# A change to a kernel

A Trainium2 kernel in Tile for eight cores. Each change is traced through the code before it is run; then its result is given, and at the end why.

## The inputs

From the reference program:

~~~python
kernel_name = 'mk_hybrid_d1_jaxref_r8_0e1078'
~~~

The reference program's inputs, by name, type and shape, before any split over the cores:

~~~text
L0_attn_a_x: bfloat16 [16, 256, 128]
L0_attn_a_Wqkv: bfloat16 [384, 128]
L0_attn_a_bqkv: bfloat16 [384]
L0_attn_a_Wproj: bfloat16 [128, 128]
L0_attn_a_bproj: bfloat16 [128]
L0_attn_a_qn_w: bfloat16 [8]
L0_attn_a_kn_w: bfloat16 [8]
L0_attn_b_Wq: bfloat16 [128, 128]
L0_attn_b_Wk: bfloat16 [128, 128]
L0_attn_b_Wv: bfloat16 [128, 128]
L0_attn_b_Wo: bfloat16 [128, 128]
L0_attn_b_lambda_q1: bfloat16 [8]
L0_attn_b_lambda_k1: bfloat16 [8]
L0_attn_b_lambda_q2: bfloat16 [8]
L0_attn_b_lambda_k2: bfloat16 [8]
L0_ffn_gate_w: bfloat16 [8, 128]
L0_ffn_w1: bfloat16 [8, 128, 128]
L0_ffn_w2: bfloat16 [8, 128, 128]
L0_ffn_w3: bfloat16 [8, 128, 128]
L0_ffn_w1s: bfloat16 [1, 128, 128]
L0_ffn_w2s: bfloat16 [1, 128, 128]
L0_ffn_w3s: bfloat16 [1, 128, 128]
~~~

## The kernel

This version passes the check below. Parts that the changes do not touch are left out, as marked.

~~~python
import contextlib
import heapq
import math
import numpy as np
import ml_dtypes
from concourse import mybir
import concourse.bass as bass
F32 = mybir.dt.float32
BF16 = mybir.dt.bfloat16
AF = mybir.ActivationFunctionType
OP = mybir.AluOpType
AX = mybir.AxisListType
LAMBDA_INIT = 0.8 - 0.6 * math.exp(-0.3 * 1)
P = 128
def input_shard_spec():
    return {"L0_attn_a_x": (("core_a", "core_b", "hbm"), None, None)}
def _rope_tables():
    T, d = 256, 8
    inv_freq = 1.0 / 10000.0 ** (np.arange(0, d, 2, dtype=np.float64) / d)
    pos = np.arange(T, dtype=np.float64)
    freqs = np.repeat(pos[:, None] * inv_freq[None, :], 2, axis=-1)
    sv = (np.arange(0, d, 2, dtype=np.float64) + 0.4 * d) / (1.4 * d)
    power = (pos - T // 2) / 512.0
    scale = sv[None, :] ** power[:, None]
    scale = np.concatenate([scale, scale], axis=-1)
    sc = d ** -0.5
    cq, sq = np.cos(freqs) * scale * sc, np.sin(freqs) * scale * sc
    ck, sk = np.cos(freqs) / scale, np.sin(freqs) / scale
    tile = lambda a: np.tile(a.T, (16, 1))
    c = np.concatenate([tile(cq), tile(ck)], axis=1)
    s = np.concatenate([tile(sq), tile(sk)], axis=1)
    return np.concatenate([c, s], axis=1).astype(np.float32)
def bc_(ap, dim, n):
    sh = list(ap.shape)
    sh[dim] = n
    return ap.broadcast_to(sh)
def dv(n):
    return 0.067 + 0.00104 * n
def dv2(n):
    return 0.068 + 0.00052 * n
def ac(n, sbuf=False, aps=0):
    return (0.093 if sbuf else 0.051) + 0.000833 * n + 0.093 * aps
def pe(n):
    return 0.0006 * n
ALPHA = 1.0
N_WARM, WARM0 = 75, 0.4
SLOTS = {"h": 8, "S": 3, "pv": 1, "E": 10}
REC_LO, REC_HI = math.exp(-60.0), math.exp(60.0)
LAT = {"T": 0.195, "A": 0.17, "D": 0.15, "P": 0.15}
SAME = {"T": 0.0, "A": 0.143, "D": 0.127, "P": 0.106}
STAGE = [""]
PRIO = {"prep_a1": -20.0}
class PT:
    def __init__(self, pool, tag, shape, dt, name, takes=None):
        self.pool, self.tag, self.shape, self.dt, self.name = pool, tag, shape, dt, name
        self.tile = None
        self.takes = takes or (tag,)
        self.users = []
    def __call__(self):
        if self.tile is None:
            self.tile = self.pool.tile(self.shape, self.dt, name=self.name, tag=self.tag)
        return self.tile[:]
class Graph:
    def __init__(self, slots):
        self.ops, self.writers, self.slots = [], {}, slots
    def __call__(self, engs, fn, r=(), w=(), t0=0.0, bias=0.0):
        if isinstance(engs, tuple):
            engs = [engs]
        i = len(self.ops)
        preds = set()
        for k in r:
            preds.update(self.writers[k])
        for k in w:
            self.writers.setdefault(k, [])
            if isinstance(k, PT):
                preds.update(x for x in self.writers[k] if self.ops[x]["engs"][0][0] != engs[0][0])
            self.writers[k].append(i)
        for k in set(r) | set(w):
            if isinstance(k, PT):
                k.users.append(i)
        self.ops.append(dict(engs=engs, fn=fn, preds=preds, t0=t0, bias=bias, stage=STAGE[0], pts=[k for k in dict.fromkeys(list(r) + list(w)) if isinstance(k, PT)]))
        return i
    def schedule(self):
        ops = self.ops
        n = len(ops)
        succ = [[] for _ in range(n)]
        for i, o in enumerate(ops):
            for p in o["preds"]:
                succ[p].append(i)
        bl = [0.0] * n
        for i in range(n - 1, -1, -1):
# ... lines 92 to 100 left out
        order = []
# ... lines 102 to 177 left out
        self.makespan = max(tt + dict(ops[i]["engs"])[e] for tt, i, e in order)
        return order
def kernel(tc, ins, outs):
    nc = tc.nc
    out = outs[0]
    ident_d = nc.inline_tensor(np.eye(P).astype(ml_dtypes.bfloat16), name="ident_c")
    rope_d = nc.inline_tensor(_rope_tables(), name="rope_c")
    m4 = np.repeat((np.arange(P)[:, None] // 8 % 4 == np.arange(4)[None, :]).astype(np.float32), P, axis=1)
    mask_d = nc.inline_tensor(m4.astype(ml_dtypes.bfloat16), name="mask_c")
    V = {"D": nc.vector, "P": nc.gpsimd}
    with contextlib.ExitStack() as stack, tc.sbuf_pool(name="const", bufs=1) as cp, \
         tc.sbuf_pool(name="pexp", bufs=10) as pp, \
         tc.psum_pool(name="ph", bufs=SLOTS["h"]) as ph:
        every = [cp.tile([P, 8, P], BF16, name=f"every{i}") for i in range(4)]
        every_m = [cp.tile([P, 8, P], BF16, name=f"every_m{i}") for i in range(4)]
        mine_m = [cp.tile([P, P], BF16, name=f"mine_m{i}") for i in range(4)]
        okall = cp.tile([P, 8, 1], F32, name="okall")
        mine = [cp.tile([P, P], BF16, name=f"mine{i}") for i in range(4)]
        cc = stack.enter_context(tc.collective(replica_groups=[list(range(8))], shared_outs=[e[:] for e in every + every_m] + [okall[:]], sems=9))
        xb = cp.tile([P, 4, P], BF16, name="xb")
        ident = cp.tile([P, P], BF16, name="ident")
        mask = cp.tile([P, 4, P], BF16, name="mask")
        wqkv_r = cp.tile([P, 3, P], BF16, name="wqkv_r")
        wsq_r = cp.tile([P, 5, P], BF16, name="wsq_r")
        gate_r = cp.tile([8, P], BF16, name="gate_r")
        w1 = cp.tile([P, 9, P], BF16, name="w1")
        w3 = cp.tile([P, 9, P], BF16, name="w3")
        w2 = cp.tile([P, 9, P], BF16, name="w2")
        brow = cp.tile([P, 384], BF16, name="brow")
        bpb = cp.tile([P, P], BF16, name="bpb")
        nw = cp.tile([P, 2], BF16, name="nw")
        lam4 = cp.tile([P, 4, 8], BF16, name="lam4")
        rope = cp.tile([P, 2, 512], F32, name="rope")
        nc.scalar.preload_act_table_set("natural_log_exp_and_others")
        x = ins["L0_attn_a_x"]
        kM = {(k, b): cp.tile([P, 4, 256], BF16, name=f"kM{k}{b}") for k in "ab" for b in range(2)}
        for b in range(2):
            nc.gpsimd.memset(kM["a", b][:], 0.0)
        zeros = cp.tile([P, P], BF16, name="zeros")
        nc.vector.memset(zeros[:], 0.0)
        nc.vector.memset(brow[:], 0.0)
        nc.sync.dma_start(out=xb[:, 0:2], in_=x[0].rearrange("(t p) d -> p t d", p=P))
        nc.scalar.dma_start(out=wqkv_r[:], in_=ins["L0_attn_a_Wqkv"].rearrange("(g p) d -> p g d", p=P))
        nc.sync.dma_start(out=ident[:], in_=ident_d[:, :])
        nc.scalar.dma_start(out=brow[0:1, :], in_=ins["L0_attn_a_bqkv"][:].unsqueeze(0))
        nc.sync.dma_start(out=xb[:, 2:4], in_=x[1].rearrange("(t p) d -> p t d", p=P))
        for i, k in enumerate(("qn_w", "kn_w")):
            nc.scalar.dma_start(out=nw[:, i:i + 1], in_=ins["L0_attn_a_" + k][:].partition_broadcast(16).unsqueeze(2))
        nc.sync.dma_start(out=mask[:], in_=mask_d.rearrange("p (h q) -> p h q", h=4))
        nc.sync.dma_start(out=wsq_r[:, 0], in_=ins["L0_attn_a_Wproj"][:, :])
        nc.sync.dma_start(out=gate_r[:], in_=ins["L0_ffn_gate_w"][:, :])
        nc.gpsimd.dma_start(out=bpb[:], in_=ins["L0_attn_a_bproj"][:].partition_broadcast(P))
        nc.sync.dma_start(out=w1[:, 8:9], in_=ins["L0_ffn_w1s"].rearrange("e i o -> i e o"))
        nc.sync.dma_start(out=w3[:, 8:9], in_=ins["L0_ffn_w3s"].rearrange("e i o -> i e o"))
        nc.sync.dma_start(out=w1[:, 0:8], in_=ins["L0_ffn_w1"].rearrange("e i o -> i e o"))
        nc.sync.dma_start(out=w3[:, 0:8], in_=ins["L0_ffn_w3"].rearrange("e i o -> i e o"))
        nc.sync.dma_start(out=w2[:, 8:9], in_=ins["L0_ffn_w2s"].rearrange("e i o -> i e o"))
        nc.sync.dma_start(out=w2[:, 0:8], in_=ins["L0_ffn_w2"].rearrange("e i o -> i e o"))
        for i, k in enumerate(("Wq", "Wk", "Wv", "Wo")):
            nc.sync.dma_start(out=wsq_r[:, 1 + i], in_=ins["L0_attn_b_" + k][:, :])
        for i, k in enumerate(("q1", "k1", "q2", "k2")):
            nc.gpsimd.dma_start(out=lam4[:, i], in_=ins["L0_attn_b_lambda_" + k][:].partition_broadcast(P))
        nc.sync.dma_start(out=rope[:], in_=rope_d.rearrange("p (a b) -> p a b", a=2))
        ARR = dict(x0=2.4, ident=2.8, wqkv=2.6, brow=3.2, nw=4.5, mask=4.2, x1=3.2, wproj=6.0, gate=6.0, bpb=6.0, w1s=7.0, w1=8.0, w3=9.0, w2=11.0, wb=12.0, lam=9.0, rope=13.0)
        eps5 = cp.tile([P, 1], F32, name="eps5")
        eps6 = cp.tile([P, 1], F32, name="eps6")
        nc.vector.memset(eps5[:], 1e-5)
        nc.vector.memset(eps6[:], 1e-6)
        ones_r = cp.tile([P, P], BF16, name="ones_r")
        nc.vector.memset(ones_r[:], 1.0)
        le0 = cp.tile([P, 1], F32, name="le0")
        mhalf = cp.tile([P, 32], F32, name="mhalf")
        nc.vector.memset(mhalf[:], -0.5)
        va = [cp.tile([P, 2, 16, 9], BF16, name=f"va{b}") for b in range(2)]
        vb = [cp.tile([P, 2, 16, 17], BF16, name=f"vb{b}") for b in range(2)]
# ... lines 253 to 258 left out
        wqkvT = cp.tile([P, 384], BF16, name="wqkvT")
        wpT = cp.tile([P, 136], BF16, name="wpT")
        wbT = cp.tile([P, 4, P], BF16, name="wbT")
        wrT = cp.tile([P, 2, P], BF16, name="wrT")
        gwq = cp.tile([P, 1], F32, name="gwq")
        lam = cp.tile([P, 1], F32, name="lam")
        xbp = cp.tile([P, 4, P], F32, name="xbp")
        x1 = [cp.tile([P, P], F32, name=f"x1_{u}") for u in range(4)]
        x2 = [cp.tile([P, P], F32, name=f"x2_{u}") for u in range(4)]
        x3 = [cp.tile([P, P], F32, name=f"x3_{u}") for u in range(4)]
        xTb = [cp.tile([P, 256], BF16, name=f"xTb{b}") for b in range(2)]
        g = Graph(SLOTS)
        BIAS = [0.0]
        seen = {}
        G = [g]
        recs = cp.tile([P, 4, 2, 16], F32, name="recs")
        ok1 = cp.tile([P, 128], BF16, name="ok1")
        ok2 = cp.tile([P, 128], BF16, name="ok2")
        onec = cp.tile([P, 1], BF16, name="onec")
        nc.vector.memset(onec[:], 1.0)
        okc = cp.tile([P, 1], F32, name="okc")
        good = cp.tile([1, 1], mybir.dt.int32, name="good")
        def op(engs, fn, r=(), w=(), t0=0.0):
            return G[0](engs, fn, r, w, t0, BIAS[0])
        def stage(name):
            BIAS[0] = PRIO.get(name, 0.0)
            STAGE[0] = name
        def T(u, shape, dt, name):
            k = (u, name)
            if k not in seen:
                seen[k] = cp.tile(shape, dt, name=name, tag=f"{name}_{u}")
            return seen[k]
        def H(shape, dt, name):
            return PT(ph, "h", shape, dt, name)
        def evac(n, dst, src, r, w):
            return op([("D", dv(n)), ("A", ac(n))], lambda e: nc.vector.tensor_copy(dst, src()) if e == "D" else nc.scalar.copy(dst, src()), r=r, w=w)
        def transpose_block(srcs, dst, r, w, t0=0.0):
            n = len(srcs)
            ps = H([P, 512], BF16, "ps_w")
            for i, s in enumerate(srcs):
                op(("T", 0.1), lambda e, i=i, s=s: nc.tensor.transpose(ps()[:, i * P:i * P + s.shape[0]], s, ident[0:s.shape[0], 0:s.shape[0]]), w=[ps], t0=t0)
            wd = (n - 1) * P + srcs[-1].shape[0]
            evac(wd, dst, lambda: ps()[:, 0:wd], [ps], w)
        def setup_a():
            transpose_block([wqkv_r[:, i] for i in range(3)], wqkvT[:], (), ["wqkvT"], ARR["ident"])
            op(("D", 0.07), lambda e: nc.vector.scalar_tensor_tensor(out=gwq[:], in0=nw[:, 0:1], scalar=8.0 ** -0.5, in1=nw[:, 1:2], op0=OP.mult, op1=OP.mult), w=["gwq"], t0=ARR["nw"] + 1.5)
        def setup_p():
            op(("P", 1.105), lambda e: nc.gpsimd.tensor_tensor(out=xbp[:], in0=xb[:], in1=bc_(bpb[:].unsqueeze(1), 1, 4), op=OP.add), w=["xbp"], t0=ARR["bpb"] + 2)
            transpose_block([wsq_r[:, 0], gate_r[:, :]], wpT[:], (), ["wpT0"], ARR["gate"] + 4)
            op(("P", 0.16), lambda e: nc.gpsimd.tensor_scalar(out=wpT[:, P:P + 8], in0=wpT[:, P:P + 8], scalar1=-1.0, scalar2=0.0, op0=OP.mult, op1=OP.add), r=["wpT0"], w=["wpT"])
        def setup_b():
            transpose_block([wsq_r[:, 1 + i] for i in range(4)], wbT[:].rearrange("p a b -> p (a b)"), (), ["wbT0"], ARR["wb"] + 6)
            op(("P", 0.257), lambda e: nc.gpsimd.tensor_scalar(out=wbT[:, 3], in0=wbT[:, 3], scalar1=1.0 - LAMBDA_INIT, scalar2=0.0, op0=OP.mult, op1=OP.add), r=["wbT0"], w=["woT"])
            src = wbT[:, 0:2].rearrange("p a (c t) -> p a c t", t=2)
            dst = wrT[:].rearrange("p a (c t) -> p a c t", t=2)
            op(("P", 0.265), lambda e: nc.gpsimd.tensor_scalar(out=dst[:, :, :, 0], in0=src[:, :, :, 1], scalar1=-1.0, scalar2=0.0, op0=OP.mult, op1=OP.add), r=["wbT0"], w=["wrT"])
            op(("P", 0.24), lambda e: nc.gpsimd.tensor_copy(dst[:, :, :, 1], src[:, :, :, 0]), r=["wbT0"], w=["wrT"])
            lp = cp.tile([P, 2, 8], F32, name="lp")
            l4 = lam4[:].rearrange("p (a c) d -> p a c d", c=2)
            ls = cp.tile([P, 2], F32, name="ls")
            l4b = cp.tile([P, 2, 4], F32, name="l4b")
            l2b = cp.tile([P, 2, 2], F32, name="l2b")
            le = cp.tile([P, 2], F32, name="le")
            op(("P", 0.17), lambda e: nc.gpsimd.tensor_tensor(out=lp[:], in0=l4[:, :, 0], in1=l4[:, :, 1], op=OP.mult), w=["lp"], t0=ARR["lam"] + 5)
            op(("P", 0.16), lambda e: nc.gpsimd.tensor_tensor(out=l4b[:], in0=lp[:, :, 0:4], in1=lp[:, :, 4:8], op=OP.add), r=["lp"], w=["l4b"])
            op(("P", 0.15), lambda e: nc.gpsimd.tensor_tensor(out=l2b[:], in0=l4b[:, :, 0:2], in1=l4b[:, :, 2:4], op=OP.add), r=["l4b"], w=["l2b"])
            op(("P", 0.15), lambda e: nc.gpsimd.tensor_tensor(out=ls[:], in0=l2b[:, :, 0], in1=l2b[:, :, 1], op=OP.add), r=["l2b"], w=["ls"])
            op(("A", 0.095), lambda e: nc.scalar.activation(le[:], ls[:], AF.Exp), r=["ls"], w=["le"])
            op(("P", 0.15), lambda e: nc.gpsimd.tensor_tensor(out=lam[:], in0=le[:, 1:2], in1=le[:, 0:1], op=OP.subtract), r=["le"], w=["lam0"])
            op(("P", 0.17), lambda e: nc.gpsimd.tensor_scalar(out=lam[:], in0=lam[:], scalar1=-LAMBDA_INIT, scalar2=None, op0=OP.add), r=["lam0"], w=["lam"])
        def ln_T(k, u, src, rk, dstT, wk):
            st = T(u, [P, 6], F32, "st")
            mv = T(u, [P, 2], F32, "mv")
            ve = T(u, [P, 1], F32, "ve")
            rs = T(u, [P, 1], F32, "rs")
            xn = T(u, [P, P], BF16, "xn")
            K = lambda s: (s, k, u)
            op(("D", 0.202), lambda e: nc.vector.bn_stats(st[:], src), r=[rk], w=[K("st")])
            op(("D", 0.075), lambda e: nc.vector.bn_aggr(mv[:], st[:]), r=[K("st")], w=[K("mv")])
            op([("D", 0.069), ("P", 0.16)], lambda e: V[e].tensor_scalar(out=ve[:], in0=mv[:, 1:2], scalar1=1e-5, scalar2=None, op0=OP.add), r=[K("mv")], w=[K("ve")])
            op(("P", 0.505), lambda e: nc.gpsimd.tensor_tensor(out=rs[:], in0=ve[:], in1=mhalf[:, 0:1], op=OP.pow), r=[K("ve")], w=[K("rs")])
            op([("D", 0.256), ("P", 0.77)], lambda e: V[e].tensor_scalar(out=xn[:], in0=src, scalar1=mv[:, 0:1], scalar2=rs[:, 0:1], op0=OP.subtract, op1=OP.mult), r=[K("rs")], w=[K("xn")])
            pt = H([P, P], BF16, "pt")
            op(("T", 0.08), lambda e: nc.tensor.transpose(pt(), xn[:], ident[:]), r=[K("xn")], w=[pt])
            evac(P, dstT, pt, [pt], [wk])
        def proj(k, u, at, rk, w, rw, resid, rr, dst, wk):
            pt = H([P, P], BF16, "pt2")
            aT = T(u, [P, P], BF16, "aT")
            op(("T", 0.08), lambda e: nc.tensor.transpose(pt(), at, ident[:]), r=[rk], w=[pt])
            evac(P, aT[:], pt, [pt], [("aT", k, u)])
            pr = H([P, P], F32, "pr")
            op(("T", 0.08), lambda e: nc.tensor.matmul(pr(), lhsT=aT[:], rhs=w, start=True, stop=True), r=[("aT", k, u), rw], w=[pr])
            op(("D", dv(P)), lambda e: nc.vector.tensor_tensor(out=dst, in0=pr(), in1=resid, op=OP.add), r=[pr, rr], w=[wk])
        def mask_q(k, u, qT, rq):
            qM = T(u, [P, 4, P], BF16, "qM")
            op([("D", 0.335), ("P", 1.15)], lambda e: V[e].tensor_tensor(out=qM[:], in0=bc_(qT.unsqueeze(1), 1, 4), in1=mask[:], op=OP.mult), r=[rq], w=[("qM", k, u)], t0=ARR["mask"])
            return qM
        def attend(k, u, b, qT, rq, v, rv, width):
# ... lines 357 to 359 left out
            for hq in range(4):
                Es = []
                for kt in range(2):
                    S = PT(ph, "h", [P, 4, P], F32, "S", ("h", "S"))
                    E = PT(pp, "E", [P, 4, P], BF16, "E")
                    op(("T", 0.3), lambda e, S=S, hq=hq, kt=kt: nc.tensor.matmul(S().rearrange("p a b -> p (a b)"), lhsT=kM[k, b][:, hq, kt * P:(kt + 1) * P], rhs=qM[:].rearrange("p a b -> p (a b)"), start=True, stop=True), r=[("qM", k, u), ("kM", k, b, hq)], w=[S])
# ... lines 366 to 373 left out
        def attend_max(k, u, b, qT, rq, v, rv, width):
# ... lines 375 to 378 left out
            for hp in range(8):
                S = H([P, 2, 256], F32, "Sm")
                E = PT(pp, "E", [P, 4, P], BF16, "E")
                ET = PT(pp, "E", [P, 4, P], BF16, "E")
                pt = H([P, 4, P], BF16, "ptm")
                nm = nmx[:, 2 * hp:2 * hp + 2]
                def body(e, S=S, E=E, ET=ET, pt=pt, nm=nm, hp=hp):
                    for i in range(2):
                        nc.tensor.matmul(S()[:, i], lhsT=qM[:, (2 * hp + i) % 4], rhs=kM[k, b][:, hp // 2], start=True, stop=True)
# ... lines 388 to 399 left out
        def prep_a(b):
# ... lines 401 to 411 left out
            K = lambda *s: s + (tg,)
            for t in range(2):
                st = T(us[t], [P, 6], F32, "st")
                op(("D", 0.202), lambda e, st=st, t=t: nc.vector.bn_stats(st[:], xb[:, us[t]]), w=[K("st", t)], t0=ARR[f"x{b}"])
                op(("D", 0.075), lambda e, st=st, t=t: nc.vector.bn_aggr(mv[:, t], st[:]), r=[K("st", t)], w=[K("mv")])
            op(("A", 0.188), lambda e: nc.scalar.activation(rsl[:], mv[:, :, 1], AF.Ln, bias=eps5[:, 0:1]), r=[K("mv")], w=[K("rsl0")])
            op(("A", 0.095), lambda e: nc.scalar.activation(rsl[:], rsl[:], AF.Exp, scale=-0.5), r=[K("rsl0")], w=[K("rsl")])
            pt0 = H([P, 256], BF16, "pt0")
            for t in range(2):
                xn = T(us[t], [P, P], BF16, "xn")
                op(("D", 0.223), lambda e, t=t, xn=xn: nc.vector.tensor_scalar(out=xn[:], in0=xb[:, us[t]], scalar1=mv[:, t, 0:1], scalar2=rsl[:, t:t + 1], op0=OP.subtract, op1=OP.mult), r=[K("rsl")], w=[K("xn", t)])
                op(("T", 0.107), lambda e, t=t, xn=xn: nc.tensor.transpose(pt0()[:, t * P:(t + 1) * P], xn[:], ident[:]), r=[K("xn", t)], w=[pt0], t0=ARR["ident"])
            op(("D", 0.198), lambda e: nc.vector.tensor_copy(xT[:], pt0()), r=[pt0], w=[K("xT")])
            if b == 0:
                setup_a()
            pqs = []
            for t in range(2):
                pq = H([P, 384], F32, "pq")
                pqs.append(pq)
                op(("T", 0.35), lambda e, pq=pq: nc.tensor.matmul(pq(), lhsT=ones_r[:], rhs=brow[:], start=True, stop=False), r=[] if b == 0 else [K("xT")], w=[pq], t0=ARR["brow"])
                op(("T", 0.35), lambda e, pq=pq, t=t: nc.tensor.matmul(pq(), lhsT=xT[:, t * P:(t + 1) * P], rhs=wqkvT[:], start=False, stop=True), r=[K("xT"), "wqkvT"], w=[pq])
                op(("A", 0.264), lambda e, pq=pq, t=t: nc.scalar.activation(sq[:, t], pq()[:, 0:256], AF.Square), r=[pq], w=[K("sq", t)])
                op(("D", 0.335), lambda e, t=t: nc.vector.tensor_reduce(out=ms[:, 32 * t:32 * t + 32], in_=sq[:, t].rearrange("p (h d) -> p h d", d=8), axis=AX.X, op=OP.add), r=[K("sq", t)], w=[K("ms", t)])
            op(("A", 0.24), lambda e: nc.scalar.activation(rs[:], ms[:], AF.Ln, scale=0.125, bias=eps6[:, 0:1]), r=[K("ms", 0), K("ms", 1)], w=[K("rs0"), "ln"])
            op(("A", 0.147), lambda e: nc.scalar.activation(rs[:], rs[:], AF.Exp, scale=-0.5), r=[K("rs0")], w=[K("rs", 0), K("rs", 1)])
            if b == 1:
                stage("table")
                op(("A", 1.38), lambda e: nc.scalar.activation(le0[:], eps5[:], AF.Tanh), r=["ln"], w=["table"])
                stage("prep_a1")
            pt = H([P, 2, 256], BF16, "ptqk")
            for t in range(2):
                op(("D", 0.335), lambda e, t=t: nc.vector.tensor_tensor(out=qk[:, t].rearrange("p (h d) -> p h d", d=8), in0=pqs[t]()[:, 0:256].rearrange("p (h d) -> p h d", d=8),
                   in1=bc_(rs[:, 32 * t:32 * t + 32].unsqueeze(2), 2, 8), op=OP.mult), r=[K("rs", t), pqs[t]], w=[K("qk", t)])
                for i in range(2):
                    op(("T", 0.107), lambda e, t=t, i=i: nc.tensor.transpose(pt()[:, i, t * P:(t + 1) * P], qk[:, t, i * P:(i + 1) * P], ident[:]), r=[K("qk", t)], w=[pt])
                op(("A", 0.158), lambda e, t=t: nc.scalar.copy(va[b][:, t, :, 0:8], pqs[t]()[:, 256:384].rearrange("p (h d) -> p h d", d=8)), r=[pqs[t]], w=[("va", b)])
            op(("D", 0.258), lambda e: nc.vector.tensor_scalar(out=qT[:], in0=pt()[:, 0], scalar1=gwq[:, 0:1], scalar2=None, op0=OP.mult), r=[pt, "gwq"], w=[("qT", "a", b)])
            op([("A", 0.264), ("D", 0.335)], lambda e: nc.scalar.copy(kT[:], pt()[:, 1]) if e == "A" else nc.vector.tensor_copy(kT[:], pt()[:, 1]), r=[pt], w=[("kT", "a", b)])
            for i in range(4):
                sl = slice(32 * i, 32 * i + 32)
                op([("D", 0.134), ("P", 0.4)], lambda e, i=i, sl=sl: V[e].tensor_copy(kM["a", b][sl, i], kT[sl, :]), r=[("kT", "a", b)], w=[("kM", "a", b, i)])
            return qT
        def ffn(k, u, xin, rx, dst, wk, tail=False):
            K = lambda *s: s + (k, u)
            xT = T(u, [P, P], BF16, "xTf")
            ln_T(k, u, xin, rx, xT[:], K("xTf"))
            gg = T(u, [P, 9, P], BF16, "g")
            th = T(u, [P, 9, P], BF16, "th")
            h3 = T(u, [P, 9, P], BF16, "h3")
            uu = T(u, [P, 9, P], BF16, "uu")
            mx = T(u, [P, 8], F32, "mx")
            ex = T(u, [P, 8], F32, "ex")
            sm = T(u, [P, 1], F32, "sm")
            mk = T(u, [P, 8], F32, "mk")
            rc = T(u, [P, 1], F32, "rc")
            sc = T(u, [P, 8], BF16, "sc")
            xe = T(u, [P, 8, P], BF16, "xe")
            lg = H([P, 8], F32, "lg")
            op(("T", 0.03), lambda e: nc.tensor.matmul(lg(), lhsT=xT[:], rhs=wpT[:, P:P + 8], start=True, stop=True), r=[K("xTf"), "wpT"], w=[lg])
            op(("D", 0.073), lambda e: nc.vector.max(mx[:], lg()), r=[lg], w=[K("mx")])
            op(("A", 0.244), lambda e: nc.scalar.activation(ex[:], lg(), AF.Exp, scale=-1.0, bias=mx[:, 7:8], accum_out=sm[:]), r=[lg, K("mx")], w=[K("ex")])
            op(("D", 0.138), lambda e: nc.vector.scalar_tensor_tensor(out=mk[:], in0=lg(), scalar=mx[:, 6:7], in1=ex[:], op0=OP.is_le, op1=OP.mult), r=[lg, K("ex")], w=[K("mk")])
            op(("D", 0.075), lambda e: nc.vector.reciprocal(rc[:], sm[:]), r=[K("ex")], w=[K("rc")])
            op(("D", 0.133), lambda e: nc.vector.tensor_scalar(out=sc[:], in0=mk[:], scalar1=rc[:, 0:1], scalar2=None, op0=OP.mult), r=[K("mk"), K("rc")], w=[K("sc")])
            def experts(e0, n, xin_of, rxe):
                hl = H([P, 512], F32, "hl")
                hv = lambda: hl()[:, 0:n * 256].rearrange("p (n a b) -> p n a b", n=n, a=2)
                sl = slice(e0, e0 + n)
                def mms(e):
                    h = hv()
                    for i in range(n):
                        nc.tensor.matmul(h[:, i, 0], lhsT=w1[:, e0 + i], rhs=xin_of(e0 + i), start=True, stop=True)
                        nc.tensor.matmul(h[:, i, 1], lhsT=w3[:, e0 + i], rhs=xin_of(e0 + i), start=True, stop=True)
                op(("T", 0.16 * n), mms, r=[rxe], w=[hl])
                op(("A", ac(P * n)), lambda e: nc.scalar.activation(th[:, sl], hv()[:, :, 0], AF.Tanh, scale=0.5), r=[hl, "table"], w=[K("th", e0)])
                op([("A", ac(P * n)), ("D", dv(P * n))], lambda e: nc.scalar.copy(h3[:, sl], hv()[:, :, 1]) if e == "A" else nc.vector.tensor_copy(h3[:, sl], hv()[:, :, 1]), r=[hl], w=[K("h3", e0)])
                op(("D", dv(P * n)), lambda e: nc.vector.scalar_tensor_tensor(out=uu[:, sl], in0=th[:, sl], scalar=1.0, in1=hv()[:, :, 0], op0=OP.add, op1=OP.mult), r=[hl, K("th", e0)], w=[K("uu", e0)])
                op([("P", 0.141 + 0.242 * n), ("D", 0.068 + 0.067 * n)], lambda e: V[e].tensor_tensor(out=gg[:, sl], in0=uu[:, sl], in1=h3[:, sl], op=OP.mult), r=[K("uu", e0), K("h3", e0)], w=[K("g")])
            experts(8, 1, lambda e: xT[:], K("xTf"))
            for ep in range(2):
                bc = H([P, 4, P], F32, "bc")
                def bcm(e, ep=ep, bc=bc):
                    for i in range(4):
                        nc.tensor.matmul(bc()[:, i], lhsT=bc_(sc[:, 4 * ep + i:4 * ep + i + 1], 1, P), rhs=ident[:], start=True, stop=True)
                op(("T", 0.32), bcm, r=[K("sc")], w=[bc])
                op(("D", 0.602), lambda e, ep=ep, bc=bc: nc.vector.tensor_tensor(out=xe[:, 4 * ep:4 * ep + 4], in0=bc(), in1=bc_(xT[:].unsqueeze(1), 1, 4), op=OP.mult), r=[bc], w=[K("xe", ep)])
            for ep in range(4):
                experts(2 * ep, 2, lambda e: xe[:, e], K("xe", ep // 2))
            y = H([P, P], F32, "y")
            def ym(e):
                for i, ee in enumerate([8, 0, 1, 2, 3, 4, 5, 6, 7]):
                    nc.tensor.matmul(y(), lhsT=gg[:, ee], rhs=w2[:, ee], start=i == 0, stop=i == 8)
            op(("T", 0.7), ym, r=[K("g")], w=[y])
            op(("D", dv(P)), lambda e: nc.vector.scalar_tensor_tensor(out=dst, in0=y(), scalar=0.5, in1=xin, op0=OP.mult, op1=OP.add), r=[y], w=[wk])
        def prep_b(b):
            xT = xTb[b]
            qT = T(f"b{b}", [P, 256], BF16, "qTb")
            ms = []
# ... lines 510 to 517 left out
                op(("D", 0.602), lambda e, pc=pc, mi=mi, i=i: nc.vector.tensor_tensor(out=mi[:], in0=pc(), in1=rope[:, i], op=OP.mult), r=[pc], w=[("m1", b, i)])
            op([("D", 0.202), ("P", 0.63)], lambda e: V[e].tensor_tensor(out=qT[:], in0=ms[0][:, 0:256], in1=ms[1][:, 0:256], op=OP.add), r=[("m1", b, 0), ("m1", b, 1)], w=[("qT", "b", b)])
            for i in range(4):
                sl = slice(32 * i, 32 * i + 32)
                op([("D", 0.202), ("P", 0.63)], lambda e, i=i, sl=sl: V[e].tensor_tensor(out=kM["b", b][sl, i], in0=ms[0][sl, 256:512], in1=ms[1][sl, 256:512], op=OP.add), r=[("m1", b, 0), ("m1", b, 1)], w=[("kM", "b", b, i)])
# ... lines 523 to 531 left out
            return qT
        def post_a(u, pv, pvv):
            rec = recs[:, u, 0]
            at = T(u, [P, P], BF16, "at")
            op(("D", 0.165), lambda e: nc.vector.reciprocal(rec, pvv()[:, :, 8]), r=[pv], w=[("rec", "a", u)])
            op(("D", 0.202), lambda e: nc.vector.tensor_tensor(out=at[:].rearrange("p (h d) -> p h d", d=8), in0=pvv()[:, :, 0:8], in1=bc_(rec.unsqueeze(2), 2, 8), op=OP.mult), r=[pv, ("rec", "a", u)], w=[("at", "a", u)])
            proj("a", u, at[:], ("at", "a", u), wpT[:, 0:P], "wpT0", xbp[:, u], "xbp", x1[u][:], ("x1", u))
        def post_b(u, pv, pvv):
# ... lines 540 to 546 left out
            K = lambda s: (s, "b", u)
            mm = m[:].rearrange("p (h c) d -> p h c d", c=2)
            op(("D", 0.165), lambda e: nc.vector.reciprocal(rec, pvv()[:, :, 16]), r=[pv], w=[K("rec")])
            op(("D", 0.335), lambda e: nc.vector.tensor_tensor(out=m[:], in0=pvv()[:, :, 0:16], in1=bc_(rec.unsqueeze(2), 2, 16), op=OP.mult), r=[pv, K("rec")], w=[K("m")])
            op([("D", 0.202), ("P", 0.4)], lambda e: V[e].tensor_tensor(out=d[:], in0=mm[:, :, 0], in1=mm[:, :, 1], op=OP.add), r=[K("m")], w=[K("d")])
            op([("D", 0.202), ("P", 0.4)], lambda e: V[e].tensor_tensor(out=sq[:], in0=d[:], in1=d[:], op=OP.mult), r=[K("d")], w=[K("sq")])
            op(("D", 0.202), lambda e: nc.vector.tensor_reduce(out=ms[:], in_=sq[:], axis=AX.X, op=OP.add), r=[K("sq")], w=[K("ms0")])
            op(("D", 0.073), lambda e: nc.vector.tensor_scalar(out=ms[:], in0=ms[:], scalar1=1.0 / 16, scalar2=1e-5, op0=OP.mult, op1=OP.add), r=[K("ms0")], w=[K("ms")])
            op(("P", 1.619), lambda e: nc.gpsimd.tensor_tensor(out=rs[:], in0=ms[:], in1=mhalf[:, 0:8], op=OP.pow), r=[K("ms")], w=[K("rs")])
            op([("D", 0.202), ("P", 0.4)], lambda e: V[e].tensor_tensor(out=at[:].rearrange("p (h d) -> p h d", d=16), in0=d[:], in1=bc_(rs[:].unsqueeze(2), 2, 16), op=OP.mult), r=[K("rs"), K("d")], w=[K("at")])
            proj("b", u, at[:], K("at"), wbT[:, 3], "woT", x2[u][:], ("x2", u), x3[u][:], ("x3", u))
        def run(att, qa, dst, send):
            for u in range(4):
                b, t = divmod(u, 2)
                qT = qa[b]
                stage(f"att_a{u}")
                pv = att("a", u, b, qT[:, t * P:(t + 1) * P], ("qT", "a", b), va[b], ("va", b), 9)
                stage(f"post_a{u}")
                post_a(u, *pv)
                stage(f"ffn_a{u}")
                ffn("a", u, x1[u][:], ("x1", u), x2[u][:], ("x2", u))
                stage(f"ln_b{u}")
                ln_T("lb", u, x2[u][:], ("x2", u), xTb[b][:, t * P:(t + 1) * P], ("xTb", u))
            qb = []
            for b in range(2):
                stage(f"prep_b{b}")
                qb.append(prep_b(b))
            for u in range(4):
                b, t = divmod(u, 2)
                stage(f"att_b{u}")
                pv = att("b", u, b, qb[b][:, t * P:(t + 1) * P], ("qT", "b", b), vb[b], ("vb", b), 17)
                stage(f"post_b{u}")
                post_b(u, *pv)
                stage(f"ffn_b{u}")
                ffn("b", u, x3[u][:], ("x3", u), dst[u][:], ("mine", u), tail=u == 3)
                send(u)
        stage("warm")
        wt = PT(ph, "h", [P, 512], F32, "warm", ("h", "pv"))
        for i in range(N_WARM):
            g(("T", 0.11), lambda e: nc.tensor.matmul(wt()[:, 0:P], lhsT=zeros[:], rhs=zeros[:], start=True, stop=True), w=[wt], t0=WARM0, bias=-1000.0)
        qa = []
        for b in range(2):
            stage(f"prep_a{b}")
            qa.append(prep_a(b))
        stage("setup_p")
        setup_p()
        stage("setup_b")
        setup_b()
        def send(u):
            op(("P", 0.1), lambda e: cc.remote_dma_broadcast_einops(every[u][:], mine[u][:], remote_sem=cc.sems[u], repeat="R p f -> S p R f"), r=[("mine", u)])
        run(attend, qa, mine, send)
        stage("flag")
        rv = recs[:].rearrange("p a b c -> p (a b c)")
        kr = [("rec", "a", u) for u in range(4)] + [("rec", "b", u) for u in range(4)]
        op(("D", 0.2), lambda e: nc.vector.tensor_scalar(out=ok1[:], in0=rv, scalar1=REC_LO, scalar2=None, op0=OP.is_ge), r=kr, w=["ok1"])
        op(("D", 0.2), lambda e: nc.vector.scalar_tensor_tensor(out=ok2[:], in0=rv, scalar=REC_HI, in1=ok1[:], op0=OP.is_le, op1=OP.mult, accum_out=okc[:]), r=["ok1"], w=["ok2"])
        op(("P", 0.1), lambda e: cc.remote_dma_broadcast_einops(okall[:], okc[:], remote_sem=cc.sems[4], repeat="R p f -> S p R f"), r=["ok2"])
        order = g.schedule()
        print("MAKESPAN", g.makespan)
        with tc.manual_schedule(engines={mybir.EngineType.PE, mybir.EngineType.Activation, mybir.EngineType.DVE, mybir.EngineType.Pool}):
            for t, i, e in order:
                g.ops[i]["fn"](e)
        o = out.rearrange("(r b) (t p) d -> b t p r d", b=2, p=P)
        cc.wait_inc(cc.sems[4], 16, acquire=[okall[:]])
        fl = ph.tile([1, 8], F32, name="fl", tag="h")
        okb = cp.tile([P, 8], BF16, name="okb")
        goodf = cp.tile([1, 1], F32, name="goodf")
        nc.vector.tensor_scalar(out=okb[:], in0=okall[:].rearrange("p r f -> p (r f)"), scalar1=128.0, scalar2=None, op0=OP.is_equal)
        nc.tensor.matmul(fl[:], lhsT=onec[:], rhs=okb[:], start=True, stop=True)
        nc.vector.tensor_reduce(out=goodf[:], in_=fl[:], axis=AX.X, op=OP.add)
        nc.vector.tensor_copy(good[:], goodf[:])
        for u in range(4):
            cc.wait_inc(cc.sems[u], 16, acquire=[every[u][:]])
            nc.sync.dma_start(out=o[u // 2, u % 2], in_=every[u][:])
        n_good = nc.values_load(good[0:1, 0:1], min_val=0, max_val=P * 8)
        with tc.If(n_good < P * 8, preferred_fallthrough_block=False):
            safe = Graph({})
            for k in ("wqkvT", "gwq", "xbp", "wpT0", "wpT", "wbT0", "woT", "wrT", "lam") + tuple(("qT", "a", b) for b in range(2)) + tuple(("kM", "a", b, i) for b in range(2) for i in range(4)) + tuple(("va", b) for b in range(2)):
                safe.writers[k] = []
            safe.writers["table"] = []
            G[0] = safe
            run(attend_max, qa, mine_m, lambda u: None)
            for x in safe.ops:
                x["fn"](x["engs"][0][0])
            for u in range(4):
                cc.remote_dma_broadcast_einops(every_m[u][:], mine_m[u][:], remote_sem=cc.sems[5 + u], repeat="R p f -> S p R f")
            for u in range(4):
                cc.wait_inc(cc.sems[5 + u], 16, acquire=[every_m[u][:]])
                nc.sync.dma_start(out=o[u // 2, u % 2], in_=every_m[u][:])
~~~

## The check

Each version is built for the chip and then run in the instruction-level simulator with its race detector on. The run must end, and the outputs must be finite and agree with the reference within bounds. A version can fail by a data race, a semaphore race, a deadlock, NaN or inf, wrong values, a read of memory that it has not written, or a refusal by the build. The simulator fills memory that was never written with NaN and refuses most reads of bytes that still belong to an earlier tile. Tile gives a tile its slot at its first write; tiles of one tag take their slots in the order in which the code first writes them, while other ready work may be reordered; a deadlock over slots is found when the kernel is built.

## Change 1, to the kernel above

~~~diff
--- before.py
+++ after.py
@@ -17,7 +17,7 @@
 def _rope_tables():
     T, d = 256, 8
     inv_freq = 1.0 / 10000.0 ** (np.arange(0, d, 2, dtype=np.float64) / d)
-    pos = np.arange(T, dtype=np.float64)
+    pos = np.concatenate([np.arange(0, T, 2), np.arange(1, T, 2)]).astype(np.float64)
     freqs = np.repeat(pos[:, None] * inv_freq[None, :], 2, axis=-1)
     sv = (np.arange(0, d, 2, dtype=np.float64) + 0.4 * d) / (1.4 * d)
     power = (pos - T // 2) / 512.0
@@ -44,7 +44,7 @@
     return 0.0006 * n
 ALPHA = 1.0
 N_WARM, WARM0 = 75, 0.4
-SLOTS = {"h": 8, "S": 3, "pv": 1, "E": 10}
+SLOTS = {"h": 8, "S": 3, "pv": 1, "E": 16}
 REC_LO, REC_HI = math.exp(-60.0), math.exp(60.0)
 LAT = {"T": 0.195, "A": 0.17, "D": 0.15, "P": 0.15}
 SAME = {"T": 0.0, "A": 0.143, "D": 0.127, "P": 0.106}
@@ -63,7 +63,7 @@
 class Graph:
     def __init__(self, slots):
         self.ops, self.writers, self.slots = [], {}, slots
-    def __call__(self, engs, fn, r=(), w=(), t0=0.0, bias=0.0):
+    def __call__(self, engs, fn, r=(), w=(), t0=0.0, bias=0.0, unless=None):
         if isinstance(engs, tuple):
             engs = [engs]
         i = len(self.ops)
@@ -78,7 +78,7 @@
         for k in set(r) | set(w):
             if isinstance(k, PT):
                 k.users.append(i)
-        self.ops.append(dict(engs=engs, fn=fn, preds=preds, t0=t0, bias=bias, stage=STAGE[0], pts=[k for k in dict.fromkeys(list(r) + list(w)) if isinstance(k, PT)]))
+        self.ops.append(dict(engs=engs, fn=fn, preds=preds, t0=t0, bias=bias, stage=STAGE[0], unless=unless, pts=[k for k in dict.fromkeys(list(r) + list(w)) if isinstance(k, PT)]))
         return i
     def schedule(self):
         ops = self.ops
@@ -186,14 +186,14 @@
     mask_d = nc.inline_tensor(m4.astype(ml_dtypes.bfloat16), name="mask_c")
     V = {"D": nc.vector, "P": nc.gpsimd}
     with contextlib.ExitStack() as stack, tc.sbuf_pool(name="const", bufs=1) as cp, \
-         tc.sbuf_pool(name="pexp", bufs=10) as pp, \
+         tc.sbuf_pool(name="pexp", bufs=16) as pp, \
          tc.psum_pool(name="ph", bufs=SLOTS["h"]) as ph:
-        every = [cp.tile([P, 8, P], BF16, name=f"every{i}") for i in range(4)]
-        every_m = [cp.tile([P, 8, P], BF16, name=f"every_m{i}") for i in range(4)]
-        mine_m = [cp.tile([P, P], BF16, name=f"mine_m{i}") for i in range(4)]
+        every = [cp.tile([P, 8, 256], BF16, name=f"every{i}") for i in range(2)]
+        every_m = [cp.tile([P, 8, 256], BF16, name=f"every_m{i}") for i in range(2)]
+        mine_m = [cp.tile([P, 256], BF16, name=f"mine_m{i}") for i in range(2)]
         okall = cp.tile([P, 8, 1], F32, name="okall")
-        mine = [cp.tile([P, P], BF16, name=f"mine{i}") for i in range(4)]
-        cc = stack.enter_context(tc.collective(replica_groups=[list(range(8))], shared_outs=[e[:] for e in every + every_m] + [okall[:]], sems=9))
+        mine = [cp.tile([P, 256], BF16, name=f"mine{i}") for i in range(2)]
+        cc = stack.enter_context(tc.collective(replica_groups=[list(range(8))], shared_outs=[e[:] for e in every + every_m] + [okall[:]], sems=5))
         xb = cp.tile([P, 4, P], BF16, name="xb")
         ident = cp.tile([P, P], BF16, name="ident")
         mask = cp.tile([P, 4, P], BF16, name="mask")
@@ -216,11 +216,11 @@
         zeros = cp.tile([P, P], BF16, name="zeros")
         nc.vector.memset(zeros[:], 0.0)
         nc.vector.memset(brow[:], 0.0)
-        nc.sync.dma_start(out=xb[:, 0:2], in_=x[0].rearrange("(t p) d -> p t d", p=P))
+        nc.sync.dma_start(out=xb[:, 0:2], in_=x[0].rearrange("(p t) d -> p t d", t=2))
         nc.scalar.dma_start(out=wqkv_r[:], in_=ins["L0_attn_a_Wqkv"].rearrange("(g p) d -> p g d", p=P))
         nc.sync.dma_start(out=ident[:], in_=ident_d[:, :])
         nc.scalar.dma_start(out=brow[0:1, :], in_=ins["L0_attn_a_bqkv"][:].unsqueeze(0))
-        nc.sync.dma_start(out=xb[:, 2:4], in_=x[1].rearrange("(t p) d -> p t d", p=P))
+        nc.sync.dma_start(out=xb[:, 2:4], in_=x[1].rearrange("(p t) d -> p t d", t=2))
         for i, k in enumerate(("qn_w", "kn_w")):
             nc.scalar.dma_start(out=nw[:, i:i + 1], in_=ins["L0_attn_a_" + k][:].partition_broadcast(16).unsqueeze(2))
         nc.sync.dma_start(out=mask[:], in_=mask_d.rearrange("p (h q) -> p h q", h=4))
@@ -238,7 +238,7 @@
         for i, k in enumerate(("q1", "k1", "q2", "k2")):
             nc.gpsimd.dma_start(out=lam4[:, i], in_=ins["L0_attn_b_lambda_" + k][:].partition_broadcast(P))
         nc.sync.dma_start(out=rope[:], in_=rope_d.rearrange("p (a b) -> p a b", a=2))
-        ARR = dict(x0=2.4, ident=2.8, wqkv=2.6, brow=3.2, nw=4.5, mask=4.2, x1=3.2, wproj=6.0, gate=6.0, bpb=6.0, w1s=7.0, w1=8.0, w3=9.0, w2=11.0, wb=12.0, lam=9.0, rope=13.0)
+        ARR = dict(x0=2.25, ident=2.8, wqkv=2.6, brow=3.2, nw=4.5, mask=4.2, x1=3.7, wproj=6.0, gate=6.0, bpb=6.0, w1s=7.0, w1=8.0, w3=9.0, w2=11.0, wb=12.0, lam=9.0, rope=13.0)
         eps5 = cp.tile([P, 1], F32, name="eps5")
         eps6 = cp.tile([P, 1], F32, name="eps6")
         nc.vector.memset(eps5[:], 1e-5)
@@ -278,8 +278,8 @@
         nc.vector.memset(onec[:], 1.0)
         okc = cp.tile([P, 1], F32, name="okc")
         good = cp.tile([1, 1], mybir.dt.int32, name="good")
-        def op(engs, fn, r=(), w=(), t0=0.0):
-            return G[0](engs, fn, r, w, t0, BIAS[0])
+        def op(engs, fn, r=(), w=(), t0=0.0, unless=None):
+            return G[0](engs, fn, r, w, t0, BIAS[0], unless)
         def stage(name):
             BIAS[0] = PRIO.get(name, 0.0)
             STAGE[0] = name
@@ -421,15 +421,15 @@
                 xn = T(us[t], [P, P], BF16, "xn")
                 op(("D", 0.223), lambda e, t=t, xn=xn: nc.vector.tensor_scalar(out=xn[:], in0=xb[:, us[t]], scalar1=mv[:, t, 0:1], scalar2=rsl[:, t:t + 1], op0=OP.subtract, op1=OP.mult), r=[K("rsl")], w=[K("xn", t)])
                 op(("T", 0.107), lambda e, t=t, xn=xn: nc.tensor.transpose(pt0()[:, t * P:(t + 1) * P], xn[:], ident[:]), r=[K("xn", t)], w=[pt0], t0=ARR["ident"])
-            op(("D", 0.198), lambda e: nc.vector.tensor_copy(xT[:], pt0()), r=[pt0], w=[K("xT")])
+            evac(256, xT[:], pt0, [pt0], [K("xT")])
             if b == 0:
                 setup_a()
             pqs = []
             for t in range(2):
                 pq = H([P, 384], F32, "pq")
                 pqs.append(pq)
-                op(("T", 0.35), lambda e, pq=pq: nc.tensor.matmul(pq(), lhsT=ones_r[:], rhs=brow[:], start=True, stop=False), r=[] if b == 0 else [K("xT")], w=[pq], t0=ARR["brow"])
-                op(("T", 0.35), lambda e, pq=pq, t=t: nc.tensor.matmul(pq(), lhsT=xT[:, t * P:(t + 1) * P], rhs=wqkvT[:], start=False, stop=True), r=[K("xT"), "wqkvT"], w=[pq])
+                op(("T", 0.35), lambda e, pq=pq: nc.tensor.matmul(pq(), lhsT=ones_r[:], rhs=brow[:], start=True, stop=False), r=[] if b == 0 else [K("xT")], w=[pq, K("bq", t)], t0=ARR["brow"])
+                op(("T", 0.35), lambda e, pq=pq, t=t: nc.tensor.matmul(pq(), lhsT=xT[:, t * P:(t + 1) * P], rhs=wqkvT[:], start=False, stop=True), r=[K("xT"), K("bq", t), "wqkvT"], w=[pq])
                 op(("A", 0.264), lambda e, pq=pq, t=t: nc.scalar.activation(sq[:, t], pq()[:, 0:256], AF.Square), r=[pq], w=[K("sq", t)])
                 op(("D", 0.335), lambda e, t=t: nc.vector.tensor_reduce(out=ms[:, 32 * t:32 * t + 32], in_=sq[:, t].rearrange("p (h d) -> p h d", d=8), axis=AX.X, op=OP.add), r=[K("sq", t)], w=[K("ms", t)])
             op(("A", 0.24), lambda e: nc.scalar.activation(rs[:], ms[:], AF.Ln, scale=0.125, bias=eps6[:, 0:1]), r=[K("ms", 0), K("ms", 1)], w=[K("rs0"), "ln"])
@@ -445,13 +445,13 @@
                 for i in range(2):
                     op(("T", 0.107), lambda e, t=t, i=i: nc.tensor.transpose(pt()[:, i, t * P:(t + 1) * P], qk[:, t, i * P:(i + 1) * P], ident[:]), r=[K("qk", t)], w=[pt])
                 op(("A", 0.158), lambda e, t=t: nc.scalar.copy(va[b][:, t, :, 0:8], pqs[t]()[:, 256:384].rearrange("p (h d) -> p h d", d=8)), r=[pqs[t]], w=[("va", b)])
-            op(("D", 0.258), lambda e: nc.vector.tensor_scalar(out=qT[:], in0=pt()[:, 0], scalar1=gwq[:, 0:1], scalar2=None, op0=OP.mult), r=[pt, "gwq"], w=[("qT", "a", b)])
+            op([("D", 0.258), ("A", 0.357)], lambda e: nc.vector.tensor_scalar(out=qT[:], in0=pt()[:, 0], scalar1=gwq[:, 0:1], scalar2=None, op0=OP.mult) if e == "D" else nc.scalar.mul(qT[:], pt()[:, 0], gwq[:, 0:1]), r=[pt, "gwq"], w=[("qT", "a", b)])
             op([("A", 0.264), ("D", 0.335)], lambda e: nc.scalar.copy(kT[:], pt()[:, 1]) if e == "A" else nc.vector.tensor_copy(kT[:], pt()[:, 1]), r=[pt], w=[("kT", "a", b)])
             for i in range(4):
                 sl = slice(32 * i, 32 * i + 32)
                 op([("D", 0.134), ("P", 0.4)], lambda e, i=i, sl=sl: V[e].tensor_copy(kM["a", b][sl, i], kT[sl, :]), r=[("kT", "a", b)], w=[("kM", "a", b, i)])
             return qT
-        def ffn(k, u, xin, rx, dst, wk, tail=False):
+        def ffn(k, u, xin, rx, dst, wk):
             K = lambda *s: s + (k, u)
             xT = T(u, [P, P], BF16, "xTf")
             ln_T(k, u, xin, rx, xT[:], K("xTf"))
@@ -466,6 +466,7 @@
             rc = T(u, [P, 1], F32, "rc")
             sc = T(u, [P, 8], BF16, "sc")
             xe = T(u, [P, 8, P], BF16, "xe")
+            bs = T(u, [P, 8, P], BF16, "bs")
             lg = H([P, 8], F32, "lg")
             op(("T", 0.03), lambda e: nc.tensor.matmul(lg(), lhsT=xT[:], rhs=wpT[:, P:P + 8], start=True, stop=True), r=[K("xTf"), "wpT"], w=[lg])
             op(("D", 0.073), lambda e: nc.vector.max(mx[:], lg()), r=[lg], w=[K("mx")])
@@ -494,7 +495,14 @@
                     for i in range(4):
                         nc.tensor.matmul(bc()[:, i], lhsT=bc_(sc[:, 4 * ep + i:4 * ep + i + 1], 1, P), rhs=ident[:], start=True, stop=True)
                 op(("T", 0.32), bcm, r=[K("sc")], w=[bc])
-                op(("D", 0.602), lambda e, ep=ep, bc=bc: nc.vector.tensor_tensor(out=xe[:, 4 * ep:4 * ep + 4], in0=bc(), in1=bc_(xT[:].unsqueeze(1), 1, 4), op=OP.mult), r=[bc], w=[K("xe", ep)])
+                half = slice(4 * ep, 4 * ep + 4)
+                def xe1(e, half=half, bc=bc):
+                    if e == "D":
+                        nc.vector.tensor_tensor(out=xe[:, half], in0=bc(), in1=bc_(xT[:].unsqueeze(1), 1, 4), op=OP.mult)
+                    else:
+                        nc.scalar.copy(bs[:, half], bc())
+                i1 = op([("D", 0.602), ("A", 0.478)], xe1, r=[bc], w=[K("bs", ep)])
+                op([("D", 0.335), ("P", 1.11)], lambda e, half=half: V[e].tensor_tensor(out=xe[:, half], in0=bs[:, half], in1=bc_(xT[:].unsqueeze(1), 1, 4), op=OP.mult), r=[K("bs", ep)], w=[K("xe", ep)], unless=i1)
             for ep in range(4):
                 experts(2 * ep, 2, lambda e: xe[:, e], K("xe", ep // 2))
             y = H([P, P], F32, "y")
@@ -578,8 +586,9 @@
                 stage(f"post_b{u}")
                 post_b(u, *pv)
                 stage(f"ffn_b{u}")
-                ffn("b", u, x3[u][:], ("x3", u), dst[u][:], ("mine", u), tail=u == 3)
-                send(u)
+                ffn("b", u, x3[u][:], ("x3", u), dst[b][:, t * P:(t + 1) * P], ("mine", b))
+            for b in range(2):
+                send(b)
         stage("warm")
         wt = PT(ph, "h", [P, 512], F32, "warm", ("h", "pv"))
         for i in range(N_WARM):
@@ -592,22 +601,23 @@
         setup_p()
         stage("setup_b")
         setup_b()
-        def send(u):
-            op(("P", 0.1), lambda e: cc.remote_dma_broadcast_einops(every[u][:], mine[u][:], remote_sem=cc.sems[u], repeat="R p f -> S p R f"), r=[("mine", u)])
+        def send(b):
+            stage(f"send{b}")
+            op(("P", 0.1), lambda e: cc.remote_dma_broadcast_einops(every[b][:], mine[b][:], remote_sem=cc.sems[b], repeat="R p f -> S p R f"), r=[("mine", b)])
         run(attend, qa, mine, send)
         stage("flag")
         rv = recs[:].rearrange("p a b c -> p (a b c)")
         kr = [("rec", "a", u) for u in range(4)] + [("rec", "b", u) for u in range(4)]
         op(("D", 0.2), lambda e: nc.vector.tensor_scalar(out=ok1[:], in0=rv, scalar1=REC_LO, scalar2=None, op0=OP.is_ge), r=kr, w=["ok1"])
         op(("D", 0.2), lambda e: nc.vector.scalar_tensor_tensor(out=ok2[:], in0=rv, scalar=REC_HI, in1=ok1[:], op0=OP.is_le, op1=OP.mult, accum_out=okc[:]), r=["ok1"], w=["ok2"])
-        op(("P", 0.1), lambda e: cc.remote_dma_broadcast_einops(okall[:], okc[:], remote_sem=cc.sems[4], repeat="R p f -> S p R f"), r=["ok2"])
+        op(("P", 0.1), lambda e: cc.remote_dma_broadcast_einops(okall[:], okc[:], remote_sem=cc.sems[2], repeat="R p f -> S p R f"), r=["ok2"])
         order = g.schedule()
         print("MAKESPAN", g.makespan)
         with tc.manual_schedule(engines={mybir.EngineType.PE, mybir.EngineType.Activation, mybir.EngineType.DVE, mybir.EngineType.Pool}):
             for t, i, e in order:
                 g.ops[i]["fn"](e)
-        o = out.rearrange("(r b) (t p) d -> b t p r d", b=2, p=P)
-        cc.wait_inc(cc.sems[4], 16, acquire=[okall[:]])
+        o = out.rearrange("(r b) (p t) d -> b p r (t d)", b=2, t=2)
+        cc.wait_inc(cc.sems[2], 16, acquire=[okall[:]])
         fl = ph.tile([1, 8], F32, name="fl", tag="h")
         okb = cp.tile([P, 8], BF16, name="okb")
         goodf = cp.tile([1, 1], F32, name="goodf")
@@ -615,9 +625,9 @@
         nc.tensor.matmul(fl[:], lhsT=onec[:], rhs=okb[:], start=True, stop=True)
         nc.vector.tensor_reduce(out=goodf[:], in_=fl[:], axis=AX.X, op=OP.add)
         nc.vector.tensor_copy(good[:], goodf[:])
-        for u in range(4):
+        for u in range(2):
             cc.wait_inc(cc.sems[u], 16, acquire=[every[u][:]])
-            nc.sync.dma_start(out=o[u // 2, u % 2], in_=every[u][:])
+            nc.sync.dma_start(out=o[u], in_=every[u][:])
         n_good = nc.values_load(good[0:1, 0:1], min_val=0, max_val=P * 8)
         with tc.If(n_good < P * 8, preferred_fallthrough_block=False):
             safe = Graph({})
@@ -627,9 +637,10 @@
             G[0] = safe
             run(attend_max, qa, mine_m, lambda u: None)
             for x in safe.ops:
-                x["fn"](x["engs"][0][0])
-            for u in range(4):
-                cc.remote_dma_broadcast_einops(every_m[u][:], mine_m[u][:], remote_sem=cc.sems[5 + u], repeat="R p f -> S p R f")
-            for u in range(4):
-                cc.wait_inc(cc.sems[5 + u], 16, acquire=[every_m[u][:]])
-                nc.sync.dma_start(out=o[u // 2, u % 2], in_=every_m[u][:])
+                if x["unless"] is None:
+                    x["fn"](x["engs"][0][0])
+            for u in range(2):
+                cc.remote_dma_broadcast_einops(every_m[u][:], mine_m[u][:], remote_sem=cc.sems[3 + u], repeat="R p f -> S p R f")
+            for u in range(2):
+                cc.wait_inc(cc.sems[3 + u], 16, acquire=[every_m[u][:]])
+                nc.sync.dma_start(out=o[u], in_=every_m[u][:])
~~~

### Trace

1. Hunks in order.
 - `_rope_tables`: `pos` becomes evens, then odds.
 - `SLOTS["E"]` and pool `pexp`: 10 to 16.
 - `Graph.__call__` and `op`: a new argument `unless`, stored in the op dict.
 - `every`, `every_m`, `mine`, `mine_m`: four tiles of 128 columns become two of 256; `sems` goes from 9 to 5.
 - `x` loads: `(t p)` becomes `(p t)`. `ARR` constants for x0 and x1 change.
 - `prep_a`: the `xT` copy goes through `evac`; key `K("bq", t)` is added; `qT` may run on A.
 - `ffn`: `tail` goes; new tile `bs`; `xe1` on D or A; a second op with `unless=i1`.
 - `run`: destination slices of `dst[b]`, sends after the loop, stage `send{b}`.
 - Flag semaphore 4 becomes 2; output view `o`; two output DMAs; the safe branch skips ops with `unless`; its semaphores become 3 and 4.

2. Token order. `x[0].rearrange("(p t) d -> p t d", t=2)` puts token 2p+t at partition p of tile t. Trip t=0 holds 0, 2, ..., 254, and t=1 holds 1, 3, ..., 255. The columns of `xTb[b]` are t*128+p, so column 0 is token 0, column 127 is token 254, column 128 is token 1 and column 255 is token 255. The new `pos` has the same order. `power` and `freqs` are both computed from `pos`, so the scale follows the permutation. Does a position mask break? The printed `mask` is `np.arange(P)[:, None] // 8 % 4 == np.arange(4)`, a head mask without token positions. `attend` prints `for kt in range(2)` over all keys. Its lines 357 to 359 and 366 to 373 are left out. Nothing printed makes the order matter elsewhere.

3. Output. `mine[b][:, t * P:(t + 1) * P]` at partition p is token 2p+t. The view `"(r b) (p t) d -> b p r (t d)"` has offset p*256 + t*128 + d, so (t d) merges into 256 contiguous elements. `o[u]` is [128, 8, 256], the shape of `every[u]`. Closed by the same token order on both sides and the equal shapes.

4. Semaphores. Main path: data on 0 and 1, flag on 2, each waited on for 16. Safe path: 3 and 4. The largest index is 4 and `sems=5`. No index is shared by two broadcasts. The wait for the flag names `cc.sems[2]`, and its sender names the same one.

5. Sends. The two writers of `("mine", 0)` are the final ops of `ffn("b", 0)` and `ffn("b", 1)`; units 2 and 3 write `("mine", 1)`. `send(b)` reads the key after both writers have been registered, so `preds` holds both. The parameter `b` of `send` is bound per call. In the safe run the send is `lambda u: None`, and the broadcasts follow the whole op loop.

6. `prep_a`. The brow matmul with `start=True` writes `pq` and `K("bq", t)`; the accumulating one reads `K("bq", t)`. The two sit on one engine, so the PT rule adds no edge, but the key now does. The Trainium skill's PSUM page says that the first matmul of a group clears the written-bits and later ones add; that order holds. `evac` reads the PSUM tile on D or A, and `nc.scalar.mul` reads PSUM with a [P, 1] scale into SBUF; both engines may read PSUM.

7. Space. `pexp` grows by 6*1024 B = 6 KiB per partition, `bs` by 4*2048 B = 8 KiB; the collective tiles keep their bytes (4*2048 against 2*4096). Growth is 14 KiB. The printed tiles are far from the roughly 208 KiB usable, so no full sum is needed.

8. `ffn`, the producer of `bs`. The code reads:
 `if e == "D": nc.vector.tensor_tensor(out=xe[:, half], in0=bc(), ...)`
 `else: nc.scalar.copy(bs[:, half], bc())`.
 With D the bytes of `bs` are not written at all; with A they are. The consumer is `V[e].tensor_tensor(out=xe[:, half], in0=bs[:, half], ...)` on D or P, registered with `unless=i1`. The intention is to omit it when `i1` went to D. Who omits it?

9. Search for readers of `unless`. `Graph.__call__` stores it. The safe loop tests `if x["unless"] is None`. The main emission loop is unchanged: `for t, i, e in order: g.ops[i]["fn"](e)`, with no test. The remaining place is `schedule`, partly left out. No hunk touches it: the headers go from `-78,7 +78,7` to `-186,14 +186,14`, with no offset. The op dict before the change had no key `unless`, so an `o["unless"]` there would have raised KeyError in the passing version. Nothing printed therefore drops the second op.

10. Could dependency order drop it? `experts(2 * ep, ...)` reads `K("xe", ep // 2)`, whose only writer is the second op, so the second op is a predecessor of four expert groups and belongs in `order`. Its `preds` hold `i1` through `K("bs", ep)`, so it is emitted after `i1`.

11. Run by hand: `ffn("a", 0)`, ep=0, `half` = 0:4. If `i1` gets A, `bs[:, 0:4]` is written and then multiplied by xT: right values. If it gets D, `xe[:, 0:4]` is correct for a moment, then the second op reads `bs[:, 0:4]` of a tile without any write and overwrites `xe` with it. `T` caches tiles by `(u, name)`, so `bs` of unit u is shared by `ffn("a", u)` and `ffn("b", u)`. In the b-pass a D choice after an A choice reads the a-pass values instead, which are finite and wrong. On the last trip, u=3, k="b", ep=1, the same two outcomes apply.

12. Is D ever chosen? There are 8 ffn calls with 2 trips each, so 16 choices between `("D", 0.602)` and `("A", 0.478)`. The choosing lines in `schedule` are left out. A is cheaper, but ACT also carries the tanh ops, evacuations and exponentials, and both engines are offered, so D for all or some of 16 is to be expected. Only 16 A choices would make every result correct.

13. Safe branch. There `x["engs"][0][0]` is "D" for `xe1`, `xe` is written directly and the second op is skipped. That branch is consistent, which confirms the meaning of `unless`; the main branch lacks the same filter.

14. Weighing. Token order, output view, semaphores, `bq` order and space close. The open fault is the consumer of `bs` that is always emitted. With D on an a-pass trip the first bad event is a read of never-written SBUF; stale values in the b-pass and NaN later come behind it. It hangs on an engine choice in unseen lines, but 16 choices make an all-A schedule unlikely. The forecast is a failure on reading `bs` before any write.

Verdict before the run: it reads memory that it has not written, or goes out of bounds (chance of passing: 14 in 100).

### Result

The version read memory that it had not written, or went out of bounds.

~~~text
concourse.bass_interp.WorkerFailure: Worker process crashed during simulation: 1 (exit code 1), 2 (exit code 1), 3 (exit code 1), 4 (exit code 1), 5 (exit code 1), 6 (exit code 1), 7 (exit code 1), 8 (exit code 1)
Worker 1 raised RuntimeError: Attempt to read data for sbuf tensor bs_261 (id: 119) accessed memory that's uninitialized
(The other workers' errors are in this exception's `raised`, and on stderr.)
~~~

## Trying a fix

Step 9 found it: the unfiltered loop `for t, i, e in order` also emits the op registered with `unless=i1`. The message's `bs_261` (id 119) is a tile `bs` that this op reads although `i1` ran on D and wrote only `xe`. The loop must skip it then.

~~~diff
--- before.py
+++ after.py
@@ -615,6 +615,8 @@
         print("MAKESPAN", g.makespan)
         with tc.manual_schedule(engines={mybir.EngineType.PE, mybir.EngineType.Activation, mybir.EngineType.DVE, mybir.EngineType.Pool}):
+            chosen = {i: e for t, i, e in order}
             for t, i, e in order:
-                g.ops[i]["fn"](e)
+                if g.ops[i]["unless"] is None or chosen[g.ops[i]["unless"]] == "A":
+                    g.ops[i]["fn"](e)
         o = out.rearrange("(r b) (p t) d -> b p r (t d)", b=2, t=2)
         cc.wait_inc(cc.sems[2], 16, acquire=[okall[:]])
~~~

Each `xe` half now has one producer: D directly, or A into `bs` followed by the product. `chosen` uses the engines that the emission itself uses, and `i1` is in `order` as a predecessor. No space or semaphore is added. Where D is skipped past, Tile still tracks `xe` from its real writer. The remaining risk is a second fault in left-out lines, such as a dependence on token order; the printed parts show none. Chance of passing: 90 in 100.

The patched version passed the check.

The run confirms that the loop needed the test: each `xe` half has one writer, and the lookup `chosen[...]` found `i1` for each marked op. The version was not run on a chip. The patch cures the fault with no added order and gives up no part of the change. The schedule likely still counts the skipped ops, in left-out lines. Which units took D stays unknown, and no hunk was tested alone.

## Why change 1 failed

The rule is the code's own: exactly one of the two forms may write an `xe` half, so each loop that emits the ops has to drop the second form when `i1` took D. Before the change one unconditional D op wrote `xe`, with no `bs` between, so a loop without a test was enough.

A chip would compute wrong values: the code overwrites the correct `xe` half with a product of leftover bytes. In the second pass a D choice after an A choice would use the earlier pass's `bs` (not run).

The trace in hindsight. Steps 8, 9 and 11 decided it.

Step 10 is false in one count: "the second op is a predecessor of four expert groups". With `K("xe", ep // 2)` each second op precedes two groups; four is the total over both halves.

Step 12 rested on the left-out choosing lines and guessed that some choice falls on D. The result settles that, and also that `schedule` did not drop the consumer. The patched version keeps the token order, `bq` key, sends and semaphores that steps 2 to 6 closed, and it passed with them.

To carry over. When a change adds a conditional op, such as one marked `unless`, to a scheduled op list, check that every loop that emits the list honours the mark, not only the fallback loop. For each engine choice, name who writes the tile that the next op reads.
